# A change to a kernel

A Trainium2 kernel in raw Bass for eight cores. Each change is traced through the code before it is run; then its result is given, and at the end why.

## The inputs

From the reference program:

~~~python
kernel_name = 'mk_vit_tower_d1_tok_img1024_r4_29ede4'
~~~

The reference program's inputs, by name, type and shape, before any split over the cores:

~~~text
x: float32 [32, 3, 256, 256]
L0_tok_scharr: float32 [2, 1, 3, 3]
L0_attn_Wq: float32 [256, 1024]
L0_attn_Wk: float32 [256, 1024]
L0_attn_Wv: float32 [256, 1024]
L0_attn_W_pre_th: float32 [16, 16]
L0_attn_W_post_th: float32 [16, 16]
L0_attn_mem_k: float32 [16, 4, 64]
L0_attn_mem_v: float32 [16, 4, 64]
L0_attn_head_scale_params: float32 [1, 16, 1, 1]
L0_attn_Wg: float32 [256, 1024]
L0_attn_bg: float32 [1024]
L0_attn_Wo: float32 [1024, 256]
L0_ffn_w1: float32 [256, 1024]
L0_ffn_b1: float32 [1024]
L0_ffn_w2: float32 [1024, 256]
L0_ffn_b2: float32 [256]
~~~

## The kernel

This version passes the check below. Parts that the changes do not touch are left out, as marked.

~~~python
from contextlib import ExitStack
import concourse.bass as bass
from concourse import mybir
F32 = mybir.dt.float32
ALU = mybir.AluOpType
ACT = mybir.ActivationFunctionType
AXIS = mybir.AxisListType
P = 128
GRAY = (0.2989, 0.587, 0.114)
LN_EPS = 1e-5
NORM_EPS = 1e-12
QK_SCALE = 10.0
# ... lines 13 to 85 left out
               ("first_moments", 1), ("first_q", 0, 0), ("first_q", 0, 1), ("first_norm", 1), ("first_k", 0, 0),
               ("first_sum_q", 0), ("first_k", 0, 1), ("mem_k", 0), ("first_turn_q", 0), ("first_xn_t", 1),
               ("first_sum_k", 0), ("first_q", 1, 0), ("first_turn_k", 0), ("dots0", 0, 8), ("first_k_rows", 0),
               ("first_q", 1, 1))
class Tally:
    def __init__(self, eng):
        self.eng, self.seen = eng, {}
    def __call__(self, sem, events=1):
        self.seen[sem.name] = (sem, self.seen.get(sem.name, (sem, 0))[1] + events)
# ... lines 95 to 105 stand in the diff
    HD = H * DH
    KT = D // P
    TT = N // P
    FT = HD // P
    WF = w1.shape[1] // P
    J = MEM + N
    R = P // H
    NB = N // R
    NP = NB // 2
# ... lines 115 to 120 left out
    ORDER = [p for n in range(NP // 2) for p in (NP - 1 - n, n)]
    LAST_ORDER = ORDER[:5] + [6, 4, 7, 2, 5, 3, 9, 11, 8, 10, 12]
    assert NP == 16 and sorted(LAST_ORDER) == sorted(ORDER)
    FIRST_ORDER = [2, 6, 4, 3, 0, 5, 1, 15, 13, 14, 11, 12, 9, 10, 8, 7]
    assert sorted(FIRST_ORDER) == sorted(ORDER) and FIRST_ORDER[-1] == ORDER[-1] and LAST_ORDER[:AHEAD + 2] == ORDER[:AHEAD + 2]
    def later(s, n, order):
        return ((s + n) % NP, order if s + n < NP else ORDER)
    def before(s, order):
        return (s - 1, order) if s else (NP - 1, ORDER)
    def new_tile(s, order):
        return all((p < NP // 2) != (order[s] < NP // 2) for p in order[:s])
# ... lines 132 to 134 left out
    def negated(p):
        return any(plan(2 * p + k)[0] == "low" for k in range(2))
    def plan(b):
        n = cols(b)
        if n <= TOPK:
            return "all", 0, 0
        drop = n - TOPK
        low = drop // 8 + 1
        return ("low", low, drop % 8) if low < 8 else ("top", TOPK // 8, 7)
    with ExitStack() as ctx:
        def sb(name, shape):
            return ctx.enter_context(nc.sbuf_tensor(name, shape, F32))
        def sem(name):
            return ctx.enter_context(nc.semaphore(name))
# ... lines 149 to 158 left out
        post_mix = sb("post_mix", [P, P])
# ... lines 160 to 178 left out
        wide = sb("wide", [P, FT, N])
# ... lines 180 to 185 left out
        mix_n = sb("mix_n", [P, 2, 2, P])
# ... lines 187 to 196 left out
        top8 = sb("top8", [P, 2, 2, 8])
        cut8 = sb("cut8", [P, 2, 2, 8])
        neg_max = sb("neg_max", [P, 2, 2])
        total = sb("total", [P, 2, 2])
        inv_total = sb("inv_total", [P, 2, 2])
# ... lines 202 to 237 left out
        pool_step = sem("pool_step")
        act_step = sem("act_step")
        dve_step = sem("dve_step")
        block_step = [sem(f"block_step{k}") for k in range(2)]
        max_step = [sem(f"max_step{k}") for k in range(2)]
        sum_step = sem("sum_step")
        pe_act = [sem(f"bank{i}_full_for_act") for i in range(4)]
        pe_dve = [sem(f"bank{i}_full_for_dve") for i in range(4)]
        bank_free = [sem(f"bank{i}_free") for i in range(4)]
        first_x_here = [sem(f"first_x_here{t}") for t in range(2)]
        first_gray = sem("first_gray")
        x_here = sem("x_here")
        x_used = sem("x_used")
        gray_ready = sem("gray_ready")
        halo_here = sem("halo_here")
        abs_ready = sem("abs_ready")
        h_ready = sem("h_ready")
        h_mid_ready = sem("h_mid_ready")
        mv_ready = sem("mv_ready")
        rstd_ready = sem("rstd_ready")
        rstd_tile = sem("rstd_tile")
        xn_tile = sem("xn_tile")
        xn_ready = sem("xn_ready")
        sum_rows_ready = sem("sum_rows_ready")
        sums_ready = sem("sums_ready")
        k_root_ready = sem("k_root_ready")
        q_root_ready = sem("q_root_ready")
# ... lines 265 to 270 left out
        h_kept = sem("h_kept")
# ... lines 272 to 284 left out
        max_ready = sem("max_ready")
        exp_ready = sem("exp_ready")
        inv_ready = sem("inv_ready")
        mix_ready = sem("mix_ready")
        pt_full = [sem(f"pt_full{k}") for k in range(2)]
# ... lines 290 to 304 left out
                return [f"{step}.{part[0]}.{part[1]}"]
            return [f"{'first_' if whose == 'first' else ''}{step}.{n}" for n in range(*part)] if step in CHUNKS else []
        def rotate(steps, among=(0, 1, 2, 3)):
            names = [u for step in steps for u in units(*step)]
            return {u: among[n % len(among)] for n, u in enumerate(names)}
        def slots(schedule):
            return [step for s in range(NP) for step in schedule[s]]
        FILL = [("first", *step) for step in FIRST_STEPS]
        TAIL = [("own", step, 1) for step in OWN_STEPS]
# ... lines 314 to 320 stand in the diff
            def batch(first, last, i):
                order, schedule = (FIRST_ORDER, FIRST_SCHEDULE) if first else (LAST_ORDER, LAST_SCHEDULE) if last else (ORDER, SCHEDULE)
                BANK.update(rotate(slots(schedule)))
# ... lines 324 to 337 stand in the diff
                after()
            steps(TAIL, B - 1)
        def hurried(step, t):
            return step == "first_norm" or step == "own_norm" and t == TT - 1
        def load_halo(eng, image):
            for dx in range(3):
                lo, hi = max(0, 1 - dx), min(D, D + 1 - dx)
                eng.dma_start(halo[dx:dx + 3 * C - 2:3, :, lo:hi], image[:, P - 1:P + 1, lo + dx - 1:hi + dx - 1]
                              ).then_inc(halo_here, 16)
        @block.sync
        def _(sp):
            tally = Tally(sp)
            def prologue():
                for r in range(2):
                    sp.sem_inc(by_row_free[r], 1)
                with nc.allow_non_contiguous_dma(reason="weights of a few hundred words, once"):
                    sp.dma_start(dots1[:, 3, 0:18],
                                   scharr.rearrange("a b c d -> (a b c d)").partition_broadcast(P)).then_inc(loaded_filters, 16)
                    sp.wait_ge(zeroed, tally(zeroed))
                    load_halo(sp, x[0])
                    for k in range(2):
                        for t, dy, col in ((0, 2, P - 1), (1, 0, 0)):
                            row = scharr[k, 0, dy:dy + 1, :]
                            taps = bass.AP(row.tensor, row.offset, [[0, C], [1, 3], [1, 1]])
                            sp.dma_start(halo_w[:, k, t, col:col + 1], taps).then_inc(loaded_halo_w, 16)
                    for n, w in enumerate((W_pre, W_post)):
                        sp.dma_start(mix_in[:, n, :], w).then_inc(loaded_pool, 16)
                    for e in range(2):
                        sp.dma_start(dots1[0:H * MEM, 5 + e, 0:DH],
                                       mem_k.rearrange("h m d -> (h m) d")).then_inc(loaded_pool, 16)
                    for n, b in enumerate((bg, b1)):
                        sp.dma_start(bias_in[FT * n:FT * n + FT], b.rearrange("(f p) -> f p", p=P)).then_inc(loaded_pool, 16)
                    sp.dma_start(head_scale_all, head_scale.rearrange("a h b c -> (a b c h)").partition_broadcast(P)
                                   ).then_inc(loaded_pool, 16)
                    sp.dma_start(b2_sb[:], b2.partition_broadcast(P)).then_inc(loaded_pool, 16)
                    sp.wait_ge(first_gray, tally(first_gray))
                sp.dma_start(wv_sb[:], Wv.rearrange("(k p) n -> p k n", p=P)).then_inc(loaded_pe, 16)
                sp.dma_start(wo_sb[:], Wo.rearrange("(f p) n -> p f n", p=P)).then_inc(loaded_wo, 16)
                for dst, src in ((wg_sb, Wg), (w1_sb, w1)):
                    sp.dma_start(dst[:], src.rearrange("(k p) n -> p k n", p=P)).then_inc(loaded_pe, 16)
                sp.dma_start(w2_sb[:], w2.rearrange("(k p) n -> p k n", p=P)).then_inc(loaded_pe, 16)
            def regroup(s, order):
                r = s % 2
                p = order[s]
                if new_tile(s, order):
                    sp.wait_ge(dots_ready, tally(dots_ready))
                sp.wait_ge(by_row_free[r], tally(by_row_free[r]))
                n = cols(2 * p + 1)
                for k in range(2):
# ... lines 387 to 389 left out
                    sp.dma_start(by_row[:, r, k, 0:n], src[i0:i0 + R, :, 0:n]).then_inc(by_row_here[r], 16)
            def background(step, i, lo=0, hi=1):
                if step == "load_x":
                    sp.wait_ge(halo_free, tally(halo_free))
                    load_halo(sp, x[i + 1])
                if step == "own_down":
                    sp.wait_ge(out_ready, tally(out_ready))
                    sp.dma_start(out[i, P * lo:P * lo + P], h_new[:, lo]).then_inc(out_stored, 16)
                if step == "add_output":
                    sp.wait_ge(out_ready, tally(out_ready))
                    sp.dma_start(out[i - 1].rearrange("(t p) d -> p t d", p=P), out_sb[:]).then_inc(out_stored, 16)
            def core(s, order, first, last):
                if s is None:
                    for n in range(AHEAD + 2):
# ... lines 404 to 410 stand in the diff
            def chain(ins):
                ins.then_inc(pool_step, 1)
                pool.wait_ge(pool_step, tally(pool_step))
            def make_gray():
                pool.wait_ge(x_here, tally(x_here, 16))
                inner = gray[:, :, 1:D + 1]
                chain(pool.tensor_scalar(inner, x_in[:, 0], GRAY[0], 1.0, ALU.mult, ALU.mult))
                for c in (1, 2):
                    chain(pool.tensor_scalar(x_in[:, c], x_in[:, c], GRAY[c], 1.0, ALU.mult, ALU.mult))
# ... lines 420 to 422 left out
            def prologue():
# ... lines 424 to 441 left out
                chain(pool.tensor_scalar(halo_w, halo_w, dots1[32:32 + 3 * C, 8, 0:1], 1.0, ALU.mult, ALU.mult))
# ... lines 443 to 453 left out
            def constants():
                pool.wait_ge(loaded_pool, tally(loaded_pool, 16 * (2 + 2 + 2 + 1 + 1)))
                pool.sem_inc(const_dve, 1)
                for n, mix in enumerate((pre_mix, post_mix)):
# ... lines 458 to 465 left out
                chain(pool.tensor_scalar(pre_mix[:], pre_mix[:], QK_SCALE, 1.0, ALU.mult, ALU.mult))
                pool.wait_ge(mv_ready, tally(mv_ready))
                mem = slice(0, H * MEM)
                chain(pool.tensor_scalar(total[mem, 0, 0:1], total[mem, 0, 0:1], NORM_EPS * NORM_EPS, 1.0, ALU.max, ALU.mult))
                chain(pool.tensor_tensor(total[mem, 0, 1:2], total[mem, 0, 0:1], power[mem, 0:1], ALU.pow))
                for e in range(2):
                    chain(pool.tensor_scalar(dots0[mem, 0, DH * e:DH * e + DH], dots1[mem, 5 + e, 0:DH], total[mem, 0, 1:2], 1.0,
                                             ALU.mult, ALU.mult))
                pool.sem_inc(const_pe, 1)
                pool.sem_inc(const_act, 1)
            def normalise_prepare(w, t0=0, t1=TT):
                pool.wait_ge(mv_ready, tally(mv_ready, t1 - t0))
                rs, sh = rstd[:, w, t0:t1], shift[:, w, t0:t1]
                chain(pool.tensor_scalar(rs, mv[:, w, t0:t1, 1], LN_EPS, 1.0, ALU.add, ALU.mult))
                chain(pool.tensor_tensor(rs, rs, power[:].to_broadcast([P, t1 - t0]), ALU.pow))
                chain(pool.tensor_tensor(sh, mv[:, w, t0:t1, 0], rs, ALU.mult))
                chain(pool.tensor_scalar(sh, sh, -1.0, 1.0, ALU.mult, ALU.mult))
                pool.sem_inc(rstd_ready, 1)
            def inverse_root(norms):
                chain(pool.tensor_scalar(norms, norms, NORM_EPS * NORM_EPS, 1.0, ALU.max, ALU.mult))
                chain(pool.tensor_tensor(norms, norms, power[:].to_broadcast([P, H]), ALU.pow))
            def spread_root(t):
                inverse_root(root_k[:, t])
                chain(pool.tensor_scalar(k_spread[:, t].rearrange("p (r h) -> p r h", h=H),
                                         root_k[:, t].unsqueeze(1).to_broadcast([P, R, H]), 1.0, 1.0, ALU.mult, ALU.mult))
            def mask_future(s, order):
                pool.wait_ge(scores_copied, tally(scores_copied))
                for k in range(2):
# ... lines 494 to 504 stand in the diff
                if s == 0 or order is FIRST_ORDER and new_tile(s, order):
                    pool.wait_ge(k_rows_ready, tally(k_rows_ready))
                pool.wait_ge(by_row_here[r], tally(by_row_here[r], 32))
                keys = by_row[:, r, :, MEM:n]
                ins = pool.tensor_tensor(keys, keys, k_rows[:, 0:n - MEM].unsqueeze(1).to_broadcast([P, 2, n - MEM]), ALU.mult)
                if s < NP - 1:
                    ins.then_inc(by_row_scaled[r], 1)
                    return
                chain(ins)
                pool.sem_inc(by_row_scaled[r], 1)
                pool.sem_inc(k_rows_free, 1)
            def core(s, order, first, last):
                if s is None:
                    scale_rows(0, order)
                    for n in range(AHEAD):
                        scale_rows(n + 1, order)
                        mask_future(n, order)
                    return
                if s + AHEAD < NP or not last:
# ... lines 524 to 530 stand in the diff
                    rs = rstd[:, 0, lo:lo + 1]
                    chain(pool.tensor_scalar(rs, mv[:, 0, lo, 1:2], LN_EPS, 1.0, ALU.add, ALU.mult))
                    chain(pool.tensor_tensor(rs, rs, power[:], ALU.pow))
                    pool.sem_inc(rstd_tile, 1)
                if step == "own_norm" and lo == 0:
                    normalise_prepare(0, lo, lo + 1)
                if step == "first_turn_q":
                    pool.wait_ge(sums_ready, tally(sums_ready))
                    inverse_root(root_q[:, lo])
# ... lines 540 to 544 left out
                if step == "scale_wo":
                    pool.wait_ge(loaded_wo, tally(loaded_wo, 16))
                    for f in range(FT):
                        chain(pool.tensor_scalar(wo_sb[:, f, :], wo_sb[:, f, :], head_scale_in[:, f:f + 1], 0.5, ALU.mult, ALU.mult))
# ... lines 549 to 558 left out
                if step == "keep_h":
                    chain(pool.tensor_copy(h_cur[:], h_new[:]))
                    pool.sem_inc(h_kept, 1)
# ... lines 562 to 568 left out
                if step == "edges" and hi == 2:
                    pool.wait_ge(abs_ready, tally(abs_ready))
# ... lines 571 to 574 left out
                if step == "root_k":
                    if lo == 0:
                        pool.wait_ge(sums_ready, tally(sums_ready))
                    for t in range(lo, hi):
                        spread_root(t)
                    if hi == TT:
                        pool.sem_inc(k_root_ready, 1)
                if step == "root_q":
                    if lo == 1:
# ... lines 584 to 590 stand in the diff
            holder = {}
            def take_bank(u):
                holder[BANK[u]] = u
                pe.wait_ge(bank_free[BANK[u]], tally(bank_free[BANK[u]]))
                return bank(u)
            def copied(u):
                if holder[BANK[u]] == u:
                    pe.wait_ge(bank_free[BANK[u]], tally.peek(bank_free[BANK[u]]))
            def prologue():
# ... lines 600 to 613 left out
            def score_products(s, order):
# ... lines 615 to 618 left out
                for at, ks, n in score_parts(p):
                    mm = pe.matmul(score_ps[r][:, at:at + len(ks) * n], pre_mix[:], by_row[:, r, ks[0]:ks[-1] + 1, 0:n],
                                   start=True, stop=True)
                mm.then_inc(score_full[r], 1)
            def post_products(s, order):
                for k in range(2):
                    b = 2 * order[s] + k
                    n = cols(b)
                    pe.wait_ge(mix_ready, tally(mix_ready))
                    pe.wait_ge(pt_free[k], tally(pt_free[k]))
                    tiles = [(j, min(j + P, n)) for j in range(0, n, P)]
                    for t, (j0, j1) in enumerate(tiles):
                        last_mm = pe.matmul(pt_ps[k][0:j1 - j0, P * t:P * t + P], probs[:, s % 2, k, j0:j1], mix_n[:, s % 2, k, :],
                                            start=True, stop=True)
                    last_mm.then_inc(pt_full[k], 1)
            def core(s, order, first, last):
# ... lines 635 to 638 left out
                if not (s == 0 and first):
                    post_products(*before(s, order))
                if s + AHEAD < NP or not last:
                    score_products(*later(s, AHEAD, order))
            def values(lo, hi):
# ... lines 644 to 647 left out
                for g in range(lo, hi):
                    u = f"values.{g}"
                    ps = take_bank(u)
                    for f in (2 * g, 2 * g + 1):
                        for n, (vals, pt, i0) in enumerate(((v_sb[:, 0], pt0, 0), (v_sb[:, 1], pt1, I1), (v_rest, pt_rest, N - R))):
# ... lines 653 to 696 left out
            def dots(name, t, heads, n):
                ps = take_bank(name)
                for at, h in enumerate(heads):
                    rows = slice(DH * (h % 2), DH * (h % 2) + DH)
                    mm = pe.matmul(ps[:, n * at:n * at + n], q_t[rows, h // 2, P * t:P * t + P], k_t[rows, h // 2, 0:n],
                                   start=True, stop=True)
                mm.then_inc(pe_act[BANK[name]], 1)
            def own_values(t):
# ... lines 705 to 711 left out
                for n in range(2):
                    u = f"own_values.{n}"
                    ps = take_bank(u)
                    for f in range(FT // 2 * n, FT // 2 * (n + 1)):
                        for at, (vals, pt, i0, i1, o0) in enumerate(parts):
                            for e in range(2):
                                h = 2 * f + e
                                o = P * (f % (FT // 2)) + o0
                                mm = pe.matmul(ps[DH * e:DH * e + DH, o:o + i1 - i0], vals[:, DH * h:DH * h + DH], pt[:, h, i0:i1],
                                               start=(at == 0), stop=(at == len(parts) - 1))
# ... lines 722 to 729 left out
            def background(step, i, lo=0, hi=1):
# ... lines 731 to 742 left out
                if step == "own_up":
                    copied("own_xn_t")
                    for n, full_sem in enumerate((pe_act, pe_dve)):
                        u = f"own_up.{n}"
                        ps = take_bank(u)
                        for at in range(WF // 2):
                            f = WF // 2 * n + at
                            for c in range(KT):
                                mm = pe.matmul(ps[:, P * at:P * at + P], w1_sb[:, c, P * f:P * f + P], xn_t[:, c, P * lo:P * lo + P],
# ... lines 752 to 843 left out
                if step in ("first_q", "first_k"):
# ... lines 845 to 850 left out
                    for at in range(FT // 2):
                        f = FT // 2 * hi + at
                        for c in range(KT):
                            mm = pe.matmul(ps[:, P * at:P * at + P], (wq_sb if step == "first_q" else wk_sb)[:, c, P * f:P * f + P],
# ... lines 855 to 865 left out
                    pe.transpose(take_bank(u)[:, 0:P], k_spread[:, lo, :], ident[:]).then_inc(pe_act[BANK[u]], 1)
                if step == "k_rows":
                    pe.wait_ge(k_root_ready, tally(k_root_ready))
                    ps = take_bank(step)
                    for t in range(TT):
                        mm = pe.transpose(ps[:, P * t:P * t + P], k_spread[:, t, :], ident[:])
                    mm.then_inc(pe_act[BANK[step]], 1)
                if step == "dots0":
                    for u in range(lo, hi):
# ... lines 875 to 881 stand in the diff
            at = {}
            def full(u):
                act.wait_ge(pe_act[BANK[u]], tally(pe_act[BANK[u]]))
                return bank(u)
            def both(ins, u, ready):
                ins.then_inc(act_step, 1)
                act.wait_ge(act_step, tally(act_step))
                act.sem_inc(bank_free[BANK[u]], 1)
                act.sem_inc(ready, 1)
            def free(ins, u):
                ins.then_inc(bank_free[BANK[u]], 1)
            def halves(ps):
                return ps[:].rearrange("p (e n) -> p e n", e=2)
            def prologue():
# ... lines 896 to 903 left out
            def constants():
                act.wait_ge(const_act, tally(const_act))
                ps = full("mem_k.0")
                act.mul(half_bg[:], ps[:, H * MEM:H * MEM + FT], 0.5)
# ... lines 908 to 912 left out
                free(ins, "mem_k.0")
            def copy_scores(s, order):
                act.wait_ge(scores_free, tally(scores_free))
                r = s % 2
                act.wait_ge(score_full[r], tally(score_full[r]))
                for at, ks, n in score_parts(order[s]):
                    ins = act.mul(scores[:, s % 4, ks[0]:ks[-1] + 1, 0:n],
                                  score_ps[r][:, at:at + len(ks) * n].rearrange("p (k n) -> p k n", n=n),
                                  -1.0 if negated(order[s]) else 1.0)
                ins.then_inc(act_step, 1)
                act.wait_ge(act_step, tally(act_step))
                act.sem_inc(score_free[r], 1)
# ... lines 925 to 931 stand in the diff
                    kind = plan(b)[0]
# ... lines 933 to 938 stand in the diff
                    n = cols(b)
                    act.wait_ge(pt_full[k], tally(pt_full[k]))
                    for t, j0 in enumerate(range(0, n, P)):
                        m = min(P, n - j0)
                        src = pt_ps[k][0:m, P * t:P * t + P].rearrange("p (r h) -> p h r", h=H)
                        dst = (pt0[0:m, :, R * b:R * b + R], pt1[0:m, :, R * b - I1:R * b - I1 + R] if b >= NB // 2 - 1 else None,
                               pt_rest)[t]
                        ins = act.copy(dst, src)
                    ins.then_inc(pt_free[k], 1)
            def core(s, order, first, last):
                if s is None:
                    for n in range(AHEAD):
                        copy_scores(n, order)
                    exponentials(0, order)
                    return
                if not (s == 0 and first):
                    copy_probs(*before(s, order))
# ... lines 956 to 963 stand in the diff
                    act.activation(xn[:, t], src[:, t], ACT.Identity, bias=shift[:, w, t:t + 1], scale=rstd[:, w, t:t + 1]
                                   ).then_inc(xn_ready, 1)
            def background(step, i, lo=0, hi=1):
                if step == "own_norm" and lo == 0:
                    act.wait_ge(rstd_ready, tally(rstd_ready))
                    act.activation(xn[:, lo], h_new[:, lo], ACT.Identity, bias=shift[:, 0, lo:lo + 1], scale=rstd[:, 0, lo:lo + 1]
                                   ).then_inc(xn_ready, 1)
                if step == "mem_k":
                    constants()
                if step == "first_edges":
                    for k, dst in enumerate((h_new, h_mid)):
                        u = f"{step}.{lo}.{k}"
                        ins = act.activation(dst[:, lo], full(u)[:, 0:D], ACT.Abs, scale=0.5)
                        both(ins, u, abs_ready) if k == 1 else free(ins, u)
                    if lo == TT - 1:
                        act.sem_inc(halo_free, 1)
                if step == "first_xn_t":
                    u = f"{step}.{lo}"
                    free(act.copy(xn_t[:, :, MEM + P * lo:MEM + P * lo + P], full(u)[:, 0:KT * P].rearrange("p (c n) -> p c n", c=KT)), u)
                if step in ("first_q", "first_k"):
                    toks = slice(P * lo, P * lo + P)
                    fs = slice(FT // 2 * hi, FT // 2 * (hi + 1))
                    dst = q_t if step == "first_q" else k_t[:, :, MEM:J]
                    u = f"{step}.{lo}.{hi}"
                    ps = full(u)[:].rearrange("p (f n) -> p f n", n=P)
                    act.copy(dst[:, fs, toks], ps)
                    free(act.activation(squares[step[-1]][:, fs, toks], ps, ACT.Square), u)
                if step in ("first_sum_q", "first_sum_k"):
                    u = f"{step}.{lo}"
                    toks = slice(P * lo, P * lo + P)
                    both(act.copy(sum_rows[step[-1]][:, toks], full(u)[:, toks]), u, sum_rows_ready)
                if step in ("first_turn_q", "first_turn_k"):
                    u = f"{step}.{lo}"
                    src = full(u)[:, P * lo:P * lo + P].rearrange("p (g m) -> p g m", g=4)[:, :, 0:4]
                    both(act.copy(roots[step[-1]][:, lo].rearrange("p (a g e) -> p g a e", a=2, g=4),
                                  src.rearrange("p g (a e) -> p g a e", a=2)), u, sums_ready)
                if step == "first_k_rows":
                    u = f"{step}.{lo}"
                    both(act.copy(k_rows[:, P * lo:P * lo + P], full(u)[:, 0:P]), u, k_rows_ready)
                if step == "own_xn_t":
                    ps = full(step)
                    both(act.copy(xn_t[:, :, P * lo:P * lo + P], ps[:, 0:KT * P].rearrange("p (c n) -> p c n", c=KT)), step, xn2_done)
                if step == "own_up":
                    u = "own_up.0"
                    ps = full(u)
                    for f in range(WF // 2):
                        ins = act.activation(q_t[:, f, P * lo:P * lo + P], ps[:, P * f:P * f + P], ACT.Relu, bias=b1_sb[:, f:f + 1])
                    free(ins, u)
                if step == "load_x":
# ... lines 1013 to 1018 stand in the diff
                    act.wait_ge(q_root_ready, tally(q_root_ready))
                if step == "dots1":
                    for h in range(lo, hi):
                        u = f"first_dots1.{h}" if i is None else f"dots1.{h}"
                        ps = full(u)
                        ins = act.mul(dots1[:, h, :], ps[:, 0:J], root_q[:, 1, h:h + 1])
                        both(ins, u, dots_ready) if h == H - 1 else free(ins, u)
                if step == "dots0":
                    for n in range(lo, hi):
# ... lines 1028 to 1030 left out
                        for e in range(2):
                            ins = act.mul(dots0[:, h + 2 * e, :], ps[:, J0 * e:J0 * e + J0], root_q[:, 0, h + 2 * e:h + 2 * e + 1])
                        both(ins, u, dots_ready) if n == 7 else free(ins, u)
                if step == "k_rows":
                    ps = full(step)
                    act.wait_ge(k_rows_free, tally(k_rows_free))
                    both(act.copy(k_rows[:], ps[:, 0:N]), step, k_rows_ready)
                if step == "v":
                    for n in range(lo, hi):
# ... lines 1040 to 1042 left out
                        if n == 4:
                            for g in range(4):
                                ins = act.copy(v_rest[:, HD // 4 * g:HD // 4 * (g + 1)], ps[32 * g:32 * g + REST, 0:HD // 4])
                            free(ins, u)
                            continue
                        ins = act.copy(v_sb[:, jt, 512 * half:512 * half + 512], ps[:])
                        if n != 1:
                            free(ins, u)
                            continue
                        ins.then_inc(act_step, 1)
                        act.wait_ge(act_step, tally(act_step))
# ... lines 1054 to 1056 left out
                if step == "gate":
                    for n in range(lo, hi):
# ... lines 1059 to 1064 left out
                        both(ins, u, gates_ready) if n == FT // 2 - 1 else free(ins, u)
                if step == "norm2":
                    normalise(1, h_mid)
                if step == "xn2_t":
# ... lines 1069 to 1071 left out
                    both(act.copy(xn2_t[:], halves(ps)), u, xn2_done)
                if step == "edges":
                    if lo == 0:
                        act.wait_ge(h_kept, tally(h_kept))
                    for k, dst in ((0, h_new[:]), (1, abs_v))[lo:hi]:
# ... lines 1077 to 1079 left out
                        both(ins, u, abs_ready) if k == 1 else free(ins, u)
                    if hi == 2:
                        act.sem_inc(halo_free, 1)
                if step == "ffn_up":
                    for n in range(lo, hi):
# ... lines 1085 to 1089 left out
                        free(ins, u)
                if step == "norm1":
                    normalise(0, h_new)
                if step == "xn_t":
                    free(act.copy(xn_t[:, :, MEM:J], halves(full("xn_t"))), "xn_t")
                if step in ("q", "k"):
                    dst = q_t if step == "q" else k_t[:, :, MEM:J]
                    for n in range(lo, hi):
                        u = f"{step}.{n}"
                        ps = full(u)
                        act.copy(dst[:, 2 * n:2 * n + 2], halves(ps))
                        free(act.activation(squares[step][:, 2 * n:2 * n + 2], halves(ps), ACT.Square), u)
                if step in ("sum_q", "sum_k"):
                    ps = full(step)
                    both(act.copy(sum_rows[step[-1]], ps[:, 0:N]), step, sum_rows_ready)
                if step in ("turn_q", "turn_k"):
                    ps = full(step)
                    for t in range(TT):
                        src = ps[:, P * t:P * t + P].rearrange("p (g m) -> p g m", g=4)[:, :, 0:4]
# ... lines 1109 to 1115 stand in the diff
            tally = Tally(dve)
            def full(u):
                dve.wait_ge(pe_dve[BANK[u]], tally(pe_dve[BANK[u]]))
                return bank(u)
            def make_first_gray(t):
                dve.wait_ge(first_x_here[t], tally(first_x_here[t], 16))
                inner = gray[:, t, 1:D + 1]
                dve.tensor_scalar(inner, x_in[:, 0, t], GRAY[0], None, ALU.mult).then_inc(dve_step, 1)
                for c in (1, 2):
                    dve.wait_ge(dve_step, tally(dve_step))
                    dve.scalar_tensor_tensor(out=inner, in0=x_in[:, c, t], scalar=GRAY[c], in1=inner, op0=ALU.mult, op1=ALU.add
# ... lines 1127 to 1129 left out
            def prologue():
                dve.wait_ge(loaded_filters, tally(loaded_filters, 16))
                dve.wait_ge(taps_ready, tally(taps_ready))
                for k in range(2):
                    for dy in range(3):
                        for dx in range(3):
                            tap = dots1[:, 3, 9 * k + 3 * dy + dx:9 * k + 3 * dy + dx + 1]
                            band = bands[:, k, dx, :]
                            if dy == 0:
                                ins = dve.tensor_scalar(band, dots1[:, dy, 0:P], tap, None, ALU.mult)
                            else:
                                ins = dve.scalar_tensor_tensor(out=band, in0=dots1[:, dy, 0:P], scalar=tap, in1=band,
                                                               op0=ALU.mult, op1=ALU.add)
# ... lines 1143 to 1154 left out
            def memory_norms():
                dve.wait_ge(const_dve, tally(const_dve))
                mem = slice(0, H * MEM)
                dve.scalar_tensor_tensor(out=dots0[mem, 1, 0:DH], in0=dots1[mem, 5, 0:DH], scalar=1.0,
                                         in1=dots1[mem, 5, 0:DH], op0=ALU.mult, op1=ALU.mult,
                                         accum_out=total[mem, 0, 0:1]).then_inc(mv_ready, 1)
            def views(s, order):
                p = order[s]
                return ([plan(2 * p + k) for k in range(2)],
                        [scores[:, s % 4, k, 0:cols(2 * p + k)] for k in range(2)],
                        [work[:, k, 0:cols(2 * p + k)] for k in range(2)])
            def find_max(s, order):
                plans, src, _ = views(s, order)
                dve.wait_ge(scores_ready, tally(scores_ready, 2))
                for k in range(2):
                    if plans[k][0] == "top":
                        dve.max(top8[:, s % 2, k, :], src[k]).then_inc(max_step[k], 1)
                    elif negated(order[s]):
                        dve.tensor_reduce(neg_max[:, s % 2, k:k + 1], src[k], AXIS.X, ALU.min).then_inc(max_ready, 1)
# ... lines 1174 to 1183 stand in the diff
                    if plans[k][0] == "low":
                        dve.max(cut8[:, s % 2, k, :], src[k]).then_inc(block_step[k], 1)
                    elif plans[k][0] == "top":
                        dve.match_replace(wrk[k], top8[:, s % 2, k, :], src[k], TAKEN).then_inc(block_step[k], 1)
            def find_cut(s, order):
                plans, src, wrk = views(s, order)
                for r in range(1, 8):
                    for k in range(2):
                        if r < plans[k][1] and not (r == 1 and plans[k][0] == "top"):
# ... lines 1193 to 1199 left out
            def cut_and_sum(s, order):
                p = order[s]
                dve.wait_ge(exp_ready, tally(exp_ready, 2))
                for k in range(2):
                    kind, rounds, at = plan(2 * p + k)
                    n = cols(2 * p + k)
                    if kind == "all":
# ... lines 1207 to 1209 left out
                    dve.scalar_tensor_tensor(out=pr, in0=scores[:, s % 4, k, 0:n], scalar=cut8[:, s % 2, k, at:at + 1], in1=pr,
                                             op0=ALU.is_ge if kind == "top" else ALU.is_le, op1=ALU.mult,
                                             accum_out=total[:, s % 2, k:k + 1]).then_inc(sum_step, 1)
            def give_inverse(s, order):
                summed = [k for k in range(2) if plan(2 * order[s] + k)[0] != "all"]
                if summed:
                    dve.wait_ge(sum_step, tally(sum_step, len(summed)))
                dve.reciprocal(inv_total[:, s % 2, :], total[:, s % 2, :]).then_inc(inv_ready, 1)
                dve.sem_inc(scores_free, 1)
            def core(s, order, first, last):
                new = (0, order) if s is None else later(s, 1, order)
                more = s is None or s + 1 < NP or not last
# ... lines 1222 to 1238 left out
            def gate_heads(lo, hi):
                for g in range(lo, hi):
# ... lines 1241 to 1245 left out
                    dve.scalar_tensor_tensor(out=heads_t[:, fs, :], in0=gate_t[:, fs, :], scalar=1.0,
                                             in1=ps[:].rearrange("p (f n) -> p f n", n=N), op0=ALU.add, op1=ALU.mult
                                             ).then_inc(bank_free[BANK[u]], 1)
            def background(step, i, lo=0, hi=1):
                own = slice(P * lo, P * lo + P)
                if hurried(step, lo):
                    dve.wait_ge(rstd_tile, tally(rstd_tile))
                    dve.tensor_scalar(xn[:, lo], h_new[:, lo], mv[:, 0, lo, 0:1], rstd[:, 0, lo:lo + 1], ALU.subtract, ALU.mult
                                      ).then_inc(xn_tile, 1)
                if step == "own_values":
                    for n in range(2):
                        u = f"own_values.{n}"
                        ps = full(u)
                        fs = slice(FT // 2 * n, FT // 2 * (n + 1))
                        if lo == 0 and n == 0:
                            dve.wait_ge(gates_ready, tally(gates_ready))
                        dve.scalar_tensor_tensor(out=heads_t[:, fs, own], in0=gate_t[:, fs, own], scalar=1.0,
                                                 in1=ps[:].rearrange("p (f n) -> p f n", n=P), op0=ALU.add, op1=ALU.mult
                                                 ).then_inc(bank_free[BANK[u]], 1)
                if step == "own_project":
                    ps = full(step)
                    if lo == 0:
                        dve.wait_ge(h_kept, tally(h_kept))
                    dve.tensor_tensor(h_new[:, lo], h_cur[:, lo], ps[:, 0:D], ALU.add).then_inc(dve_step, 1)
                    dve.wait_ge(dve_step, tally(dve_step))
                    dve.sem_inc(bank_free[BANK[step]], 1)
                    dve.bn_stats(stats[:, lo, :], h_new[:, lo]).then_inc(dve_step, 1)
                    dve.wait_ge(dve_step, tally(dve_step))
                    dve.bn_aggr(mv[:, 0, lo, :], stats[:, lo, :]).then_inc(mv_ready, 1)
                if step == "own_up":
                    u = "own_up.1"
                    ps = full(u)
                    for f in range(WF // 2):
                        at = WF // 2 + f
                        ins = dve.tensor_scalar(q_t[:, at, own], ps[:, P * f:P * f + P], b1_sb[:, at:at + 1], 0.0, ALU.add, ALU.max)
# ... lines 1281 to 1289 left out
                    gate_heads(lo, hi)
                if step == "add_project":
                    ps = full("project")
                    dve.wait_ge(h_moved, tally(h_moved))
                    dve.tensor_tensor(h_mid[:], h_mid[:], ps[:].rearrange("p (t d) -> p t d", t=TT), ALU.add).then_inc(dve_step, 1)
                    dve.wait_ge(dve_step, tally(dve_step))
                    dve.sem_inc(bank_free[BANK["project"]], 1)
                    moments(1, h_mid)
                if step == "moments":
                    dve.wait_ge(h_ready, tally(h_ready))
                    moments(0, h_new)
                if step == "first_moments":
                    dve.wait_ge(abs_ready, tally(abs_ready))
                    dve.tensor_tensor(h_new[:, lo], h_new[:, lo], h_mid[:, lo], ALU.add).then_inc(dve_step, 1)
                    dve.wait_ge(dve_step, tally(dve_step))
                    dve.bn_stats(stats[:, lo, :], h_new[:, lo]).then_inc(dve_step, 1)
                    dve.wait_ge(dve_step, tally(dve_step))
                    dve.bn_aggr(mv[:, 0, lo, :], stats[:, lo, :]).then_inc(mv_ready, 1)
                    if lo == TT - 1:
                        dve.sem_inc(h_mid_free, 1)
                if step == "add_output":
                    u = "ffn_down"
                    ps = full(u)
                    dve.wait_ge(h_mid_ready, tally(h_mid_ready))
                    dve.tensor_tensor(out_sb[:], h_mid[:], ps[:].rearrange("p (t d) -> p t d", t=TT), ALU.add
                                      ).then_inc(dve_step, 1)
                    dve.wait_ge(dve_step, tally(dve_step))
# ... lines 1317 to 1323 stand in the diff
        "L0_ffn_w2", "L0_ffn_b2"]
def kernel(**inputs):
    import numpy as _np
    import concourse.bacc as _bacc
    from concourse import mybir as _mybir
    from concourse.bass_utils import run_bass_kernel_spmd as _run
    nc = _bacc.Bacc("TRN2", target_bir_lowering=False, num_devices=1)
    images, _, rows, width = inputs["x"].shape
    assert images % CORES == 0
    share = images // CORES
    shared, args = {}, []
    for name in _INS:
# ... lines 1336 to 1341 left out
        args.append(nc.dram_tensor(f"in_{name}_dram", shape, _mybir.dt.from_np(a.dtype), kind="ExternalInput").ap())
    out = nc.dram_tensor("out_dram", (share, rows, width), _mybir.dt.float32, kind="ExternalOutput").ap()
# ... lines 1344 to 1346 left out
    r = _run(nc, per_core, core_ids=list(range(CORES)))
    return _np.concatenate([r.results[c]["out_dram"] for c in range(CORES)], axis=0)
~~~

## The check

Each version is built for the chip and then run in the instruction-level simulator with its race detector on. The run must end, and the outputs must be finite and agree with the reference within bounds. A version can fail by a data race, a semaphore race, a deadlock, NaN or inf, wrong values, a read of memory that it has not written, or a refusal by the build. The simulator fills memory that was never written with NaN and refuses most reads of bytes that still belong to an earlier tile.

## Change 1, to the kernel above

~~~diff
--- before.py
+++ after.py
@@ -95,11 +95,6 @@
         return self.seen[sem.name][1]
     def peek(self, sem, events=1):
         return self.seen.get(sem.name, (sem, 0))[1] + events
-    def settle(self, *only):
-        for name in [s.name for s in only] or list(self.seen):
-            if name in self.seen:
-                sem, events = self.seen.pop(name)
-                self.eng.sem_inc(sem, -events)
 def vit_layer(nc, x, scharr, Wq, Wk, Wv, W_pre, W_post, mem_k, mem_v, head_scale, Wg, bg, Wo, w1, b1, w2, b2, out):
     B, C, N, D = x.shape
     H, MEM, DH = mem_k.shape
@@ -314,7 +309,7 @@
         BANK = {}
         def bank(u):
             return banks[BANK[u]]
-        def run(eng, settle, prologue, background, core, after=None):
+        def run(prologue, background, core, after=None):
             def steps(todo, i):
                 for whose, step, *part in todo:
                     background(step, None if whose == "first" else i, *part)
@@ -324,14 +319,12 @@
                 for s in range(NP):
                     core(s, order, first, last)
                     steps(schedule[s], i)
-                settle()
             BANK.update(rotate(FILL))
             prologue()
             steps(FILL, None)
             core(None, FIRST_ORDER, True, False)
-            settle()
             batch(True, False, 0)
-            with eng.Fori(1, B - 1) as i:
+            for i in range(1, B - 1):
                 batch(False, False, i)
             batch(False, True, B - 1)
             if after:
@@ -404,7 +397,7 @@
                         regroup(n, order)
                 elif s + AHEAD + 2 < NP or not last:
                     regroup(*later(s, AHEAD + 2, order))
-            run(sp, tally.settle, prologue, background, core)
+            run(prologue, background, core)
         @block.gpsimd
         def _(pool):
             tally = Tally(pool)
@@ -494,11 +487,6 @@
                     n = cols(2 * order[s] + k)
                     own = scores[:, s % 4, k, n - R:n]
                     pool.tensor_tensor(own, own, future[:], ALU.subtract if negated(order[s]) else ALU.add).then_inc(scores_ready, 1)
-            def normalise_mix(s):
-                pool.wait_ge(inv_ready, tally(inv_ready))
-                for k in range(2):
-                    pool.tensor_scalar(mix_n[:, s % 2, k, :], post_mix[:], inv_total[:, s % 2, k:k + 1], 1.0, ALU.mult, ALU.mult
-                                       ).then_inc(mix_ready, 1)
             def scale_rows(s, order):
                 r = s % 2
                 n = cols(2 * order[s] + 1)
@@ -524,7 +512,6 @@
                     mask_future(*later(s, AHEAD, order))
                 if s + AHEAD + 1 < NP or not last:
                     scale_rows(*later(s, AHEAD + 1, order))
-                normalise_mix(s)
             def background(step, i, lo=0, hi=1):
                 if hurried(step, lo):
                     pool.wait_ge(mv_ready, tally(mv_ready))
@@ -584,7 +571,7 @@
                         pool.wait_ge(sums_ready, tally(sums_ready))
                     inverse_root(root_q[:, lo])
                     pool.sem_inc(q_root_ready, 1)
-            run(pool, tally.settle, prologue, background, core)
+            run(prologue, background, core)
         @block.tensor
         def _(pe):
             tally = Tally(pe)
@@ -875,7 +862,7 @@
                         copied(f"first_k.0.{u // 4}" if i is None else f"k.{u // 2}")
                         h = 4 * (u // 2) + u % 2
                         dots(f"first_dots0.{u}" if i is None else f"dots0.{u}", 0, [h, h + 2], J0)
-            run(pe, tally.settle, prologue, background, core, lambda: post_products(NP - 1, LAST_ORDER))
+            run(prologue, background, core, lambda: post_products(NP - 1, LAST_ORDER))
         @block.scalar
         def _(act):
             tally = Tally(act)
@@ -925,7 +912,10 @@
                 act.sem_inc(scores_copied, 1)
                 act.sem_inc(by_row_free[r], 1)
             def exponentials(s, order):
-                act.wait_ge(max_ready, tally(max_ready, 1 if plan(2 * order[s])[0] == "top" else 2))
+                act.wait_ge(max_ready, tally(max_ready, 2))
+                if plan(2 * order[s])[0] == "top":
+                    act.mul(neg_max[:, s % 2, :], top8[:, s % 2, :, 0], -1.0).then_inc(act_step, 1)
+                    act.wait_ge(act_step, tally(act_step))
                 for k in range(2):
                     b = 2 * order[s] + k
                     n = cols(b)
@@ -933,6 +923,10 @@
                     act.activation(probs[:, s % 2, k, 0:n], scores[:, s % 4, k, 0:n], ACT.Exp,
                                    bias=neg_max[:, s % 2, k:k + 1], scale=-1.0 if negated(order[s]) else 1.0,
                                    accum_out=total[:, s % 2, k:k + 1] if kind == "all" else None).then_inc(exp_ready, 1)
+            def normalise_mix(s, order):
+                act.wait_ge(inv_ready, tally(inv_ready))
+                for k in range(2):
+                    act.mul(mix_n[:, s % 2, k, :], post_mix[:], inv_total[:, s % 2, k:k + 1]).then_inc(mix_ready, 1)
             def copy_probs(s, order):
                 for k in range(2):
                     b = 2 * order[s] + k
@@ -956,8 +950,6 @@
                 if s + AHEAD < NP or not last:
                     copy_scores(*later(s, AHEAD, order))
                 at["slot"], at["order"], at["more"] = s, order, s + 1 < NP or not last
-                if s == NP - 1:
-                    tally.settle(*pt_full)
             def normalise(w, src):
                 act.wait_ge(rstd_ready, tally(rstd_ready))
                 for t in range(TT):
@@ -1013,6 +1005,7 @@
                     act.wait_ge(x_used, tally(x_used))
                     act.dma_start(x_in[:], x[i + 1].rearrange("c (t p) d -> p c t d", p=P)).then_inc(x_here, 16)
                 if step == "softmax":
+                    normalise_mix(at["slot"], at["order"])
                     if at["more"]:
                         exponentials(*later(at["slot"], 1, at["order"]))
                 if step in ("dots1", "dots0") and lo == 0:
@@ -1109,7 +1102,7 @@
                         ins = act.copy(roots[step[-1]][:, t].rearrange("p (a g e) -> p g a e", a=2, g=4),
                                        src.rearrange("p g (a e) -> p g a e", a=2))
                     both(ins, step, sums_ready)
-            run(act, tally.settle, prologue, background, core, lambda: copy_probs(NP - 1, LAST_ORDER))
+            run(prologue, background, core, lambda: copy_probs(NP - 1, LAST_ORDER))
             act.wait_ge(out_stored, tally(out_stored, 16 * (1 + TT)))
         @block.vector
         def _(dve):
@@ -1174,10 +1167,10 @@
                     else:
                         dve.tensor_reduce(neg_max[:, s % 2, k:k + 1], src[k], AXIS.X, ALU.max, negate=True).then_inc(max_ready, 1)
             def give_max(s, order):
-                if views(s, order)[0][0][0] == "top":
-                    for k in range(2):
+                for k, (kind, _, _) in enumerate(views(s, order)[0]):
+                    if kind == "top":
                         dve.wait_ge(max_step[k], tally(max_step[k]))
-                    dve.tensor_scalar(neg_max[:, s % 2, :], top8[:, s % 2, :, 0], -1.0, None, ALU.mult).then_inc(max_ready, 1)
+                        dve.sem_inc(max_ready, 1)
             def start_cut(s, order):
                 plans, src, wrk = views(s, order)
                 for k in range(2):
@@ -1317,7 +1310,7 @@
                     dve.sem_inc(bank_free[BANK[u]], 1)
                     dve.sem_inc(out_ready, 1)
                     dve.sem_inc(h_mid_free, 1)
-            run(dve, tally.settle, prologue, background, core)
+            run(prologue, background, core)
 CORES = 8
 _INS = ["x", "L0_tok_scharr", "L0_attn_Wq", "L0_attn_Wk", "L0_attn_Wv", "L0_attn_W_pre_th", "L0_attn_W_post_th", "L0_attn_mem_k",
         "L0_attn_mem_v", "L0_attn_head_scale_params", "L0_attn_Wg", "L0_attn_bg", "L0_attn_Wo", "L0_ffn_w1", "L0_ffn_b1",
~~~

### Trace

1. Hunks in order.
 - `Tally.settle` is deleted. It popped each seen semaphore and did `sem_inc(sem, -events)`.
 - `run` loses `eng` and `settle`. `eng.Fori(1, B - 1)` becomes `for i in range(1, B - 1)`.
 - sp, pool, pe, act and dve call `run` without settle, and the act-only `tally.settle(*pt_full)` goes.
 - `normalise_mix` (inv_ready, inv_total, post_mix, mix_n, mix_ready) leaves pool and appears on act, called in step "softmax" before `exponentials`.
 - `exponentials` always waits 2 on max_ready. For "top" it writes neg_max from top8 with `act.mul`.
 - `give_max` on dve turns from a `tensor_scalar` into neg_max to a wait on max_step[k] and a `sem_inc(max_ready, 1)` per k.

2. Counts without settle. `__call__` returns a running total, so a wait that asked for n after a subtraction now asks for n plus everything consumed earlier. Example: by_row_here[r] gets 32 per use, and 16 slots give 8 uses per r. Batch 0 has 8 waits per r, each 32 above the last, on top of the carried-over uses, and the next batch continues upward. The increments are never subtracted, so both sides grow together. `peek` uses the same total plus one. pt_full keeps its place across the batch boundary: `copy_probs(*before(0, order))` takes the next two counts. These close for a semaphore with one waiting engine.

3. Do any semaphores have two waiting engines? h_kept does: act waits in "edges" with `lo == 0`, and dve waits in "own_project" with `lo == 0`, each with its own Tally. Formerly act's settle subtracted its share, so dve's wait of 1 meant the last `keep_h`. Now dve's wait of 1 is already met by the first batch's `keep_h`. Does that expose `h_cur`? `keep_h` is chained on pool, so it completes before pool issues anything later. If it stands before a later `mask_future` of that batch, that one's scores_ready increments come after it, and dve waits for those in `find_max`. The increments of h_kept come from one queue in order. The weak wait is covered by that other path, provided the schedule puts `keep_h` before a `mask_future` whose increments dve waits for ahead of its `h_kept` wait. The schedule is left out.

4. out_stored: the final `act.wait_ge(out_stored, tally(out_stored, 16 * (1 + TT)))` counts one "add_output" store and TT "own_down" stores. If B is 2, "add_output" for `out[i - 1]` happens once and the total is exact. For larger B, earlier stores raise the semaphore. If act counted them itself, the running total stays exact. If a different engine did, the threshold is now low and could be met before the last stores. No such wait is printed, so this remains the open place.

5. Loop index: in the loop `x[i + 1]` and `out[i - 1]` are formed with Python integers i from 1 to B - 2. In bounds, and each tally is formed per trip.

6. `normalise_mix` on act: who writes its inputs? post_mix is built in pool's `constants`, which ends with `sem_inc(const_act, 1)` after its chained work. Act waits const_act in step ("mem_k", 0), inside FILL, before slot 0. inv_total comes from `dve.reciprocal(...).then_inc(inv_ready, 1)`, which act waits for. `act.mul` with a [P, 1] operand already stands in step "dots1" with `root_q`. The output is SBUF fp32. Legal.

7. Reuse of mix_n[s % 2]: at s = 2 act overwrites what PE read in `post_products(0)`. Act's core(1) did `copy_probs(0)`, which waits pt_full[k] from the last matmul of each k. Both come before softmax(2) on act's queue. mix_ready rises 2 per slot, PE takes 1 per k, and the two muls keep order because the Trainium skill, under "PSUM — Partial Sum Buffer", calls the ScalarE queue strict FIFO.

8. Reuse of inv_total: dve writes parity 0 again at s = 2 after exp_ready of slot 2. Act issues that exp in softmax(1), after `copy_probs(0)` in core(1), which saw pt_full and therefore mix_ready of slot 0. Ordered by semaphores.

9. Deadlock question: act waits inv_ready(s) before exp(s+1). `give_inverse(s)` needs sum_step from `cut_and_sum(s)`, which needs exp_ready(s), issued on act in softmax(s-1). The exp of slot 0 is issued in core(None). PE needs mix_ready(s) only in core(s+1). No printed line makes dve wait for exp(s+1) before `give_inverse(s)`. Lines 1222 to 1238 are left out; the printed definition shows only that `new` names the next slot. At the last slot, `at["more"]` guards only `exponentials`, which shows that "softmax" is scheduled there too, so mix_ready for slot 15 is supplied for the closing `post_products`.

10. max path: for "top", `dve.max(top8...)` increments max_step[k]; `give_max` waits it, then raises max_ready once. Both k give 2, matching act's 2. For "all" and "low", the reduces give 2 themselves. Could k = 0 be "low" and k = 1 "top"? Previously `give_max` looked at k = 0 only and act waited 2, so a mixed pair would have supplied just one and hung; the earlier pass excludes it. act reads `top8[:, s % 2, :, 0]` as [P, 2] and writes [P, 2], then waits act_step before `bias=neg_max`. That wait covers the read-after-write on one engine.

11. Reuse of top8 and neg_max: dve writes the same parity at slot s+2 after `cut_and_sum(s)` waited exp_ready(s), and both exps follow act's read. `match_replace` only reads top8. Closed.

12. What pool loses: the inv_ready wait. Its `mask_future` still waits scores_copied, and act raises that after scores_free from dve. `scale_rows` waits by_row_here; the k_rows handoff has k_rows_ready and k_rows_free. `spread_root` is called behind a wait for sums_ready. "keep_h" shows no wait, but its source h_new in the first batch is covered by pool's mv_ready wait in the first normalisation. No printed access depended on inv_ready.

13. Weighing. The riskiest new access is act's write of mix_n, closed by pt_full in `copy_probs`. The two weak end counts, h_kept and out_stored, are the residual danger; one is covered by scores_ready, the other rests on lines left out. No certain failure follows from the printed lines, so a pass is forecast, with a semaphore race as the next candidate.

Verdict before the run: it passes the check (chance of passing: 66 in 100).

### Result

The version failed with a data race.

~~~text
RaceCondition: Single-core race (core 0)
WRITE(wide) without proper synchronization with prior op READ(wide) which is Pool instruction #93, but this WRITE is only synchronized with Pool instructions through #89.
Prior Instruction I-508 :  PL TensorTensor wait:S[abs_ready]>=1 out=[dt.float32@h_new_set:[[512, 128], [1, 512]]] in=[dt.float32@h_new_set:[[512, 128], [1, 512]], dt.float32@wide_set:[[2048, 128], [1, 512]]] op=AluOpType.add  update:S[pool_step]++1
[cut]
~~~

## Trying a fix

The Pool add that reads `wide` and `h_new` carries `abs_ready>=1`. Act raises `abs_ready` TT times in "first_edges", for the vector engine's "first_moments"; only the next increment, in "edges", is meant for Pool. Each Tally counts its own waits, so Pool asks for 1, which "first_edges" already met, and reads early. The unnamed WRITE(wide), synchronized only through Pool #89, is likely act's Abs into `abs_v`, #93 the early read; the message is cut. Deleting `settle` set this off: it subtracted the vector engine's TT. The repair can add other engines' shares to absolute thresholds. Two slips match: "own_project" needs B - 1 earlier `h_kept` counts, and the closing `out_stored` wait needs all B - 1 "add_output" and TT "own_down" stores. Restoring `settle` would undo the change.

~~~diff
--- before.py
+++ after.py
@@ -555,5 +555,5 @@
                     pool.sem_inc(h_mid_ready, 1)
                 if step == "edges" and hi == 2:
-                    pool.wait_ge(abs_ready, tally(abs_ready))
+                    pool.wait_ge(abs_ready, TT + tally(abs_ready))
                     chain(pool.tensor_tensor(h_new[:], h_new[:], abs_v, ALU.add))
                     pool.sem_inc(h_ready, 1)
@@ -1104,5 +1104,5 @@
                     both(ins, step, sums_ready)
             run(prologue, background, core, lambda: copy_probs(NP - 1, LAST_ORDER))
-            act.wait_ge(out_stored, tally(out_stored, 16 * (1 + TT)))
+            act.wait_ge(out_stored, 16 * (B - 1 + TT))
         @block.vector
         def _(dve):
@@ -1259,5 +1259,5 @@
                     ps = full(step)
                     if lo == 0:
-                        dve.wait_ge(h_kept, tally(h_kept))
+                        dve.wait_ge(h_kept, B - 1 + tally(h_kept))
                     dve.tensor_tensor(h_new[:, lo], h_cur[:, lo], ps[:, 0:D], ALU.add).then_inc(dve_step, 1)
                     dve.wait_ge(dve_step, tally(dve_step))
~~~

Pool now asks for 3, 4 and so on with TT at 2, so each add follows its own "edges" increment. The other two thresholds equal the totals that the old subtraction implied. The new risk is a deadlock, if "keep_h" or "add_output" runs fewer times than the indices suggest. A further shared semaphore in left-out lines, or an access once ordered through Pool's `mix_ready`, could also show next. The arithmetic is firm enough to expect a pass. Chance of passing: 77 in 100.

The patched version failed with a semaphore race.

~~~text
SemaphoreRace: SP (I-298) increments semaphore 168:out_stored from 80 to 96 and is not ordered after Activation (I-8446)'s wait for it >= 80, which can be met by SP (I-294) (incremented it to 64), SP (I-296) (incremented it to 80) and also by SP (I-296) (incremented it to 80) and this update: on hardware the wait may pass after either.
~~~

### A second try, on top of the first

The run no longer reports the `wide` race; another fault now shows, because the first patch counted `out_stored` wrongly. Act waits for 80, which is 16 * (B - 1 + TT); with TT at 2, B is 4. SP I-294, I-296 and I-298 raise the semaphore to 64, 80 and 96. The last is likely the second "own_down" store. Six events of 16 exist, but B - 1 "add_output" and TT "own_down" stores are only five, so a left-out line likely adds an initial 16, as a primed buffer would. The original threshold of 16 * (1 + TT) agrees: 96 less one subtraction of 16 in each of B - 1 batches is 48. The closing wait must name the full total, 16 * (B + TT), so that I-298 is counted.

~~~diff
--- before.py
+++ after.py
@@ -1104,5 +1104,5 @@
                     both(ins, step, sums_ready)
             run(prologue, background, core, lambda: copy_probs(NP - 1, LAST_ORDER))
-            act.wait_ge(out_stored, 16 * (B - 1 + TT))
+            act.wait_ge(out_stored, 16 * (B + TT))
         @block.vector
         def _(dve):
~~~

The wait becomes 96, the value that I-298 produces, so no counted increment can be replaced by a later one. It can be met, since the message shows 96 reached. The risk left is a further increment beyond 96, or a second shared semaphore whose fault the detector had not yet reported. The wait stands at the end of Act's work, so most of the kernel has likely been checked, and a pass is expected. Chance of passing: 88 in 100.

The patched version passed the check.

The run confirms the three thresholds together (the patched version was not run on a chip). It cures the fault, adds no order beyond the intended counts and keeps the whole change. The `h_kept` and `out_stored` hunks were not tested alone. That the closing wait was a slip, and "a left-out line likely adds an initial 16", are guesses: if act took 48 earlier, the original call already gave 96.

## Why change 1 failed

The rule comes from the code: without subtraction, a waiter's target is right only if it counts every increment up to the one it means, other engines' included. Before, dve's `settle()` took its share back ahead of batch 0. The second fault was the first patch's own: an increment that an at-least wait does not count, but that could meet it in place of one it counts, must be ordered after the wait or after the increments that it counts, and the one from 80 to 96 was ordered after neither. A chip could be harmed too: the Trainium skill's architecture page says engines run in parallel and synchronise only through semaphores.

The trace in hindsight. Step 3 went wrong. It asked "Do any semaphores have two waiting engines?" and answered with `h_kept` alone. The printed lines show another: `pool.wait_ge(abs_ready, tally(abs_ready))` under "edges" and `dve.wait_ge(abs_ready, tally(abs_ready))` under "first_moments", fed by two act steps. Listing waiters per semaphore and comparing each first target with what the fill leaves behind would have found it.

Step 3 did see that dve's `h_kept` wait of 1 becomes stale, but excused it by a schedule order that it could not check. The patched version asks for B, one count per batch. Whether the old wait alone would have failed was not run.

Step 13 called the weak end counts the residual danger and so inherited the omission. It also took `h_kept` as "covered by scores_ready", which step 3 had made depend on a left-out schedule, and its forecast of a pass was wrong. Step 4's worry about `out_stored` was conditional on which engine had counted the earlier stores. The first message does not bear on it, and the second concerns only the threshold that the first patch wrote, so neither shows the original closing wait at fault. Step 2's restriction to one waiting engine was sound.

To carry over. When a change removes the subtraction of consumed semaphore counts, list every engine that waits on each semaphore and every step that raises it, then compare each waiter's targets, the first and the later ones, with all the counts raised before the increment that it means. Do not replace a running total by a fixed number while lines that feed it are unseen.
